# A change to a kernel

A Trainium2 kernel in raw Bass. Each change is traced through the code before it is run; then its result is given, and at the end why.

## The inputs

From the reference program:

~~~python
kernel_name = 'mk_gnn_preln_d4_gnn_r32_98f1df'
~~~

The reference program's inputs, by name, type and shape:

~~~text
x: float32 [50000, 64]
src: int32 [50000]
dst: int32 [50000]
edge_attr_64: float32 [50000, 64]
edge_weight: float32 [50000]
edge_weight1: float32 [50000, 1]
L0_gnn_W_f: float32 [192, 64]
L0_gnn_b_f: float32 [64]
L0_gnn_W_s: float32 [192, 64]
L0_gnn_b_s: float32 [64]
L1_gnn_W1: float32 [129, 64]
L1_gnn_b1: float32 [64]
L1_gnn_W2: float32 [64, 64]
L1_gnn_b2: float32 [64]
L2_gnn_W1l: float32 [64, 320]
L2_gnn_b1l: float32 [320]
L2_gnn_W1r: float32 [64, 320]
L2_gnn_b1r: float32 [320]
L2_gnn_att1: float32 [5, 64]
L2_gnn_bias1: float32 [64]
L2_gnn_W2l: float32 [64, 320]
L2_gnn_b2l: float32 [320]
L2_gnn_W2r: float32 [64, 320]
L2_gnn_b2r: float32 [320]
L2_gnn_att2: float32 [5, 64]
L2_gnn_bias2: float32 [64]
L2_gnn_Wfc: float32 [64, 64]
L2_gnn_bfc: float32 [64]
L3_gnn_W: float32 [64, 64]
L3_gnn_b: float32 [64]
L3_gnn_gamma: float32 [64]
L3_gnn_beta: float32 [64]
~~~

## The kernel

This version passes the check below. Parts that the changes do not touch are left out, as marked.

~~~python
from contextlib import ExitStack
import concourse.bass as bass
from concourse import mybir
F32 = mybir.dt.float32
BF16 = mybir.dt.bfloat16
I32 = mybir.dt.int32
ALU = mybir.AluOpType
ACT = mybir.ActivationFunctionType
AX = mybir.AxisListType
ds = bass.ds
P = 128
N = 50000
E = 50000
C = 64
H = 5
HC = H * C
TILES = 392
FULL = N // P
REST = N - FULL * P
BLK = 4
# ... lines 21 to 29 left out
GRP = 14
# ... lines 31 to 36 left out
SCAN_T = 25
SCAN_G = 16
SCAN_W = SCAN_G * P
SP_ROWS = SCAN_T * H
SLOPE = 0.2
# ... lines 42 to 47 left out
class Phase(ExitStack):
# ... lines 49 to 51 left out
    def sem(self, name):
        self.sems.append(self.nc.alloc_semaphore(name))
        return self.sems[-1]
# ... lines 55 to 59 left out
def wide(ap, axis, n):
    ap = ap.unsqueeze(axis)
    shape = list(ap.shape)
    shape[axis] = n
    return ap.broadcast_to(shape)
def loop(eng, n, body, peel=1):
    for j in range(peel):
        body(j, j == 0)
    with eng.Fori(peel, n) as i:
        body(i, False)
def need(eng, sem, count):
    if not (isinstance(count, int) and count <= 0):
        eng.wait_ge(sem, count)
class Chain:
    def __init__(self, eng, sem):
        self.eng, self.sem, self.n = eng, sem, 0
    def __call__(self, ins):
        self.n += 1
        ins.then_inc(self.sem, 1)
        self.eng.wait_ge(self.sem, self.n)
def build(nc, io, out):
    top = ExitStack()
    with top:
        def sb(name, shape, dt=F32, ctx=top):
            return ctx.enter_context(nc.sbuf_tensor(name, shape, dt))
        def dram(name, shape, dt=F32):
            return nc.dram_tensor(name, shape, dt, kind="Internal").ap()
        h_d = dram("h_d", (TILES * P, C))
# ... lines 88 to 90 left out
        x_d = dram("x_d", (TILES * P, C))
        al_d = dram("al_d", (4 * H, SCAN_T * SCAN_W))
        rest_d = dram("rest_d", (P, TILES + EXTRA, C))
        near_d = dram("near_d", (P, TILES + 1, C))
# ... lines 95 to 97 left out
        acc3 = acc[:, 0:(TILES + 1) * C].rearrange("p (b c) -> p b c", c=C)
        acc_h = acc[:, :].rearrange("p (b c) -> p b c", c=C + H)
        deg_in = sb("deg_in", [P, TILES + 1, 1])
        deg_out = sb("deg_out", [P, TILES])
# ... lines 102 to 115 left out
        eps = sb("eps", [P, 1])
# ... lines 117 to 161 left out
def setup(nc, io, S):
    acc, acc3, ident, ones, iota_n, iota_b = (S[k] for k in ("acc", "acc3", "ident", "ones", "iota_n", "iota_b"))
    dstf, rel, src_i, dst_i, gate = (S[k] for k in ("dstf", "rel", "src_i", "dst_i", "gate"))
    lo_i, extra_i, extra_n, extra_lo, eps, dst_d = (S[k] for k in ("lo_i", "extra_i", "extra_n", "extra_lo", "eps", "dst_d"))
    with Phase(nc) as ctx:
        def sb(name, shape, dt=F32):
            return ctx.enter_context(nc.sbuf_tensor(name, shape, dt))
        def sem(name):
            return ctx.sem((name))
# ... lines 171 to 184 left out
        square = sb("square", [P, TILES])
# ... lines 186 to 227 left out
        for g in range(2):
# ... lines 229 to 240 left out
            for s, side in enumerate("lr"):
                bias = w[f"L2_gnn_b{n}{side}"]
# ... lines 243 to 275 left out
        with nc.Block() as block:
            @block.sync
            def _(sp):
# ... lines 279 to 287 left out
                for b0 in range(0, FULL, 39):
                    sp.dma_start(acc3[:, b0:b0 + 39, :], io["x"][b0 * P:(b0 + 39) * P, :].rearrange("(b p) c -> p b c", p=P)).then_inc(s_x, 16)
                sp.dma_start(acc3[0:REST, FULL, :], io["x"][FULL * P:N, :]).then_inc(s_x, 16)
# ... lines 291 to 297 left out
                sp.dma_start(S["near_d"][:, TILES:TILES + 1, :], blank[:, :, 0:C]).then_inc(s_clean, 16)
# ... lines 299 to 305 left out
            def _(act):
                act.wait_ge(s_blank, 4)
                for dst, src in weights:
                    act.dma_start(dst, src).then_inc(s_weights, 16)
# ... lines 310 to 325 left out
            def _(dve):
# ... lines 327 to 330 left out
                nc.vector.memset(acc3[:, FULL:TILES + 1, :], 0.0).then_inc(s_blank, 1)
# ... lines 332 to 334 left out
                nc.vector.memset(eps[:, :], LN_EPS).then_inc(s_blank, 1)
# ... lines 336 to 371 left out
                chain(nc.vector.tensor_tensor(base[:, :], upto[:, :], more[:, :], ALU.subtract))
# ... lines 373 to 375 left out
                chain(nc.vector.tensor_tensor(hi[:, 0:TILES - 1], base[:, 1:TILES], base[:, 0:TILES - 1], ALU.subtract))
# ... lines 377 to 392 left out
                chain(nc.vector.scalar_tensor_tensor(out=upto[:, 0:EXTRA], in0=step[0:1, :], scalar=float(TILES), in1=a_of[0:1, :],
                                                     op0=ALU.add, op1=ALU.subtract))
# ... lines 395 to 406 left out
                for i in range(3):
                    chain(nc.vector.tensor_copy(cut_b[:, :], b0[:, :]))
                    chain(nc.vector.tensor_copy(cut[:, i, :], cut_b[:, :]))
                    chain(nc.vector.tensor_tensor(b0[:, :], b0[:, :], cut[:, i, :], ALU.subtract))
# ... lines 411 to 414 left out
                chain(nc.vector.tensor_copy(S["bias3"][:, :].rearrange("p (q c) -> p q c", q=2), wide(whole[:, :], 1, 2)))
                chain(nc.vector.tensor_reduce(bl_one[:, :], bl_col[:, :], AX.X, ALU.add))
                chain(nc.vector.scalar_tensor_tensor(out=S["gcol"][:, :], in0=bl_one[:, :], scalar=1.0 / H, in1=S["gcol"][:, :],
                                                     op0=ALU.mult, op1=ALU.add))
                for g in range(2):
                    chain(nc.vector.tensor_reduce(bl_sum[g][:, :], bl_row[g][:, :].rearrange("p (h c) -> p c h", h=H), AX.X, ALU.add))
                    chain(nc.vector.scalar_tensor_tensor(out=S["gbias"][g][:, :], in0=bl_sum[g][:, :], scalar=1.0 / H, in1=S["gbias"][g][:, :],
                                                         op0=ALU.mult, op1=ALU.add))
                for g in range(2):
# ... lines 424 to 431 left out
                    for to, of in ((0, 0), (2, 8), (4, 2), (6, 4), (8, 6)):
                        chain(nc.vector.tensor_reduce(S["acat"][g][:, NQ, to:to + 2], heads[:, of:of + 2, :], AX.X, ALU.add))
                    chain(nc.vector.tensor_tensor(att_h[g][:, 1, :], att_h[g][:, 1, :], att_h[g][:, 2, :], ALU.add))
                    chain(nc.vector.tensor_tensor(att_h[g][:, 1, :], att_h[g][:, 1, :], att_h[g][:, 0, :], ALU.mult))
                    chain(nc.vector.tensor_reduce(S["lin_b"][g][:, :], att_h[g][:, 1:2, :], AX.X, ALU.add))
# ... lines 437 to 440 left out
            def _(pe):
# ... lines 442 to 458 left out
                for n, left in enumerate((None, wide_diff)):
                    for c in range(4):
                        mm = nc.tensor.matmul(counted[:, n, :], ones[0:CT, :] if left is None else left[:, c, :], passed[:, c, :],
                                              start=(c == 0), stop=(c == 3))
                mm.then_inc(s_ends, 1)
                pe.wait_ge(s_rel, 1)
                for c in range(4):
# ... lines 466 to 492 stand in the diff
                if layer == 3:
# ... lines 494 to 578 stand in the diff
    with eng.Fori(0, (NB - LEAD) // UN) as i:
        for u in range(LEAD, LEAD + UN):
            body(i * UN + u, u, i)
def has(n, least):
    return not (isinstance(n, int) and n < least)
class NodeSums:
    def __init__(self, nc, S, ctx, name, width, more=None):
        self.nc, self.S, self.width, self.more = nc, S, width, more
        self.sums_to = S["acc_h"] if width == C + H else S["acc3"]
        self.hots = [ctx.enter_context(nc.sbuf_tensor(f"hot_{name}_{k}", [P, BLK, WIN * P], F32)) for k in range(2)]
        self.parts = [ctx.enter_context(nc.psum_tensor(f"part_{name}_{k}", [P, 2, WIN, MOVED], F32)) for k in range(2)]
        self.apart, self.hot_ready, self.summed, self.added = (ctx.sem(f"{n}_{name}") for n in ("apart", "hot_ready", "summed", "added"))
    def hot(self, act, n, k):
        need(act, self.summed, BLK * (n - 1))
        for t in range(BLK):
            ins = self.nc.scalar.activation(self.hots[k][:, t, :], self.S["iota_n"][:, :], ACT.Abs, scale=-1.0,
                                            bias=self.S["rel"][:, ds(n * BLK + t, 1)])
        ins.then_inc(self.apart, 1)
        act.wait_ge(self.apart, n + 1)
        self.nc.scalar.activation(self.hots[k][:, :, :], self.hots[k][:, :, :], ACT.Relu, scale=-1.0, bias=1.0).then_inc(self.hot_ready, 1)
# ... lines 599 to 611 left out
    def add(self, dve, n, los):
        for t in range(BLK):
# ... lines 614 to 618 left out
            ins = self.nc.vector.tensor_tensor(x, x, part[:, t % 2, :, 0:x.shape[2]], ALU.add)
            if self.more is not None:
                y = self.more[:, ds(los[t], WIN), :]
                ins = self.nc.vector.tensor_tensor(y, y, part[:, t % 2, :, C:self.width], ALU.add)
            ins.then_inc(self.added, 1)
class NearRows:
    def __init__(self, nc, S, ctx, name, table, z, z_used):
        self.nc, self.S, self.z, self.z_used = nc, S, z, z_used
        self.table = table
        def sb(n, shape, count, dt=F32):
            return [ctx.enter_context(nc.sbuf_tensor(f"{n}_{name}_{k}", shape, dt)) for k in range(count)]
# ... lines 630 to 642 left out
    def tiles(self, eng, i, row, most):
        return self.nc.values_load_multi_w_load_instructions(self.S["extra_i"][0:1, row, ds(i * RING - RING, RING)], engines=(eng.engine,),
                                                             min_val=0, max_val=most)[1]
    def fetch_rest(self, pool):
        def body(i):
            for k in range(RING):
                pool.wait_ge(self.left_ready[k], 2 * i)
                pool.wait_ge(self.rest_out[k], 16 * i)
                self.nc.gpsimd.tensor_tensor(self.spare[k][:, :], self.S["iota_p"][:, 0:1], self.S["iota_p"][:, 0:1], ALU.add).then_inc(self.asked[k], 1)
                self.nc.gpsimd.indirect_dma_start(out=self.rest[k], out_offset=None, in_=self.table[:, :],
                                                  in_offset=bass.IndirectOffsetOnAxis(ap=self.left[k][:, 0:1], axis=0)).then_inc(self.rest_in[k], 16)
        self.turns(pool, body)
    def mask_rest(self, dve):
        def body(i):
            a = self.tiles(dve, i, 0, TILES - 1)
# ... lines 658 to 669 left out
    def store_rest(self, sp):
        for k in range(RING):
            sp.sem_inc(self.rest_out[k], 16)
        def body(i):
            a = self.tiles(sp, i, 2, TILES + EXTRA - 1)
            for k in range(RING):
                sp.wait_ge(self.masked[k], i)
                sp.dma_start(self.S["rest_d"][:, ds(a[k], 1), :].rearrange("p a c -> p (a c)"), self.rest[k]).then_inc(self.rest_out[k], 16)
            for k in range(RING):
                sp.wait_ge(self.rest_out[k], 16 * i + 16)
# ... lines 680 to 689 left out
    def load(self, sp, n, u):
# ... lines 691 to 696 left out
        for t in range(BLK):
            sp.dma_start(self.near[k][:, t, :, :], self.S["near_d"][:, ds(los[t], WIN), :]).then_inc(self.near_in[k], 16)
# ... lines 699 to 701 left out
    def hot(self, dve, n, u, i):
        self.arrived(dve, u, i)
        need(dve, self.z_used, n - 1)
        for w in range(WIN):
            ins = self.nc.vector.tensor_scalar(self.hotT[u % 2][:, w, :], self.relb[u % RINGS][:, :], self.S["iota_p"][:, w:w + 1], None, ALU.is_equal)
        ins.then_inc(self.hotT_ready, 1)
# ... lines 708 to 732 left out
def gated_edges(nc, io, S):
    h_d, m_d, ident = S["h_d"], S["m_d"], S["ident"]
    m_rows = m_d.rearrange("(g b p) c -> g p b c", p=P, b=BLK)
    LAST_E = E - (NB - 1) * BLK * P
    with Phase(nc) as ctx:
        name = "e0"
        def sem(n):
            return ctx.sem(f"{n}_{name}")
        def ring(n, shape, count=RINGS):
            return [ctx.enter_context(nc.sbuf_tensor(f"{n}_{name}_{k}", shape, F32)) for k in range(count)]
        def ps(n, shape, count=2):
# ... lines 744 to 756 left out
        with nc.Block() as block:
            @block.gpsimd
            def _(pool):
                near.fetch_rest(pool)
                near.gather(pool, gathered)
# ... lines 762 to 826 left out
                def body(n, u, i):
                    turn(n, u, i)
                    if has(n, 2):
                        scatter(n - 2, u + UN - 2)
                    project(n, u)
# ... lines 832 to 835 left out
            def _(act):
# ... lines 837 to 843 left out
                def gates(n, u):
# ... lines 845 to 848 left out
                    nc.scalar.activation(by_half(ef[k]), pre[k][:, :, 0:2, 0:C], ACT.Exp, scale=-1.0).then_inc(f_step, 1)
                    act.wait_ge(s_step, 2 * n + 1)
                    nc.scalar.activation(ab[k][:, :, :], ab[k][:, :, :], ACT.Exp, scale=-1.0).then_inc(s_step, 1)
                    act.wait_ge(f_step, 2 * n + 1)
                    nc.scalar.activation(ef[k][:, :, :], ef[k][:, :, :], ACT.Ln, bias=1.0).then_inc(f_step, 1)
                    act.wait_ge(s_step, 2 * n + 2)
                    nc.scalar.activation(ln[k][:, :, :], ab[k][:, :, :], ACT.Ln, bias=1.0).then_inc(sg_ready, 1)
                    act.wait_ge(f_step, 2 * n + 2)
                    for t in range(BLK):
                        nc.scalar.activation(sg[k][:, t, :], ef[k][:, t, :], ACT.Exp, scale=-1.0,
                                             bias=S["gate"][:, ds(n * BLK + t, 1)]).then_inc(sg_ready, 1)
                def body(n, u, i):
                    copies(n, u)
                    if has(n, 1):
                        gates(n - 1, u + 1)
                        sums.hot(act, n - 1, (u + 1) % 2)
# ... lines 865 to 887 left out
                def body(n, u, i):
                    near.hot(dve, n, u, i)
                    if has(n, 4):
                        sums.add(dve, n - 4, sums.windows(dve, n - 4))
                    if has(n, 2):
                        message(n - 2, u)
                        finish_message(n - 2, u + UN - 2, i + (u - 2) // RINGS)
# ... lines 895 to 903 left out
def plain_edges(nc, io, S):
    h_d, m_d, ident = S["h_d"], S["m_d"], S["ident"]
# ... lines 906 to 908 left out
    with Phase(nc) as ctx:
        name = "e1"
        def sem(n):
            return ctx.sem(f"{n}_{name}")
        def ring(n, shape, count=RINGS, dt=F32):
            return [ctx.enter_context(nc.sbuf_tensor(f"{n}_{name}_{k}", shape, dt)) for k in range(count)]
        def one(n, shape, dt=F32):
            return ring(n, shape, 1, dt)[0]
        def ps(n, shape, count=2):
# ... lines 918 to 930 left out
        with nc.Block() as block:
            @block.gpsimd
            def _(pool):
                near.fetch_rest(pool)
                near.gather(pool, gathered)
# ... lines 936 to 1002 left out
                def body(n, u, i):
                    turn(n, u, i)
                    if has(n, 1):
                        second(n - 1, u + 1)
                        degrees(n - 1, u + 1)
                    if has(n, 2):
                        scatter(n - 2, u + UN - 2)
                    first_layer(n, u, i)
# ... lines 1011 to 1019 left out
            def _(act):
                def body(n, u, i):
# ... lines 1022 to 1029 left out
                    nc.scalar.activation(uT[k][:, :], uTp[k][:, :], ACT.Relu, bias=S["b1"][:, 0:1]).then_inc(uT_ready, 1)
# ... lines 1031 to 1033 left out
            def _(dve):
# ... lines 1035 to 1051 left out
                def digits(n, u):
                    need(dve, counted, n - 1)
                    for t in range(BLK):
                        at = ds(n * BLK + t, 1)
                        nc.vector.tensor_scalar(hot_lo[u % 2][:, t, :], S["iota_n"][:, 0:P], lof[:, at], None, ALU.is_equal)
                        ins = nc.vector.tensor_scalar(hot_hi[u % 2][:, t, :], S["iota_b"][:, :], hif[:, at], None, ALU.is_equal)
                    ins.then_inc(lo_hi, 1)
                def message(n, u, r):
                    dve.wait_ge(mp_ready, n + 1)
                    need(dve, m_out[u % RINGS], 16 * r)
                    nc.vector.tensor_tensor(m[u % RINGS][:, :, 0:C], mp[:, :, :], wide(S["b1b"][:, :], 1, BLK), ALU.add).then_inc(m_ready, 1)
                def body(n, u, i):
                    near.hot(dve, n, u, i)
                    digits(n, u)
                    if has(n, 1):
                        message(n - 1, u + UN - 1, i + (u - 1) // RINGS)
                    if has(n, 3):
                        sums.add(dve, n - 3, sums.windows(dve, n - 3))
# ... lines 1070 to 1076 left out
                nc.vector.tensor_copy(S["deg_out"][:, :], count[:, :])
# ... lines 1078 to 1098 left out
            def _(sp):
                def body(n, u, i):
                    k = u % RINGS
                    sp.wait_ge(gathered[k], 16 * BLK * (i + u // RINGS + 1))
                    sp.dma_start(m_rows[ds(n, 1)].rearrange("g p b c -> (g p) b c")[:, :, 0:C], z[k][:, :, 0:C]).then_inc(stored[k], 16)
                blocks(sp, body)
                for k in range(RINGS):
                    sp.wait_ge(stored[k], 16 * len(range(k, NB, RINGS)))
            @block.tensor
            def _(pe):
                pe.wait_ge(s_clear, 1)
                def body(n, u, i):
                    pe.wait_ge(gathered[u % RINGS], 16 * BLK * (i + u // RINGS + 1))
                    sums.multiply(pe, n, u % 2, z[u % RINGS])
                blocks(pe, body)
            @block.vector
            def _(dve):
                for k in range(RINGS):
                    nc.vector.memset(z[k][:, :, C:MOVED], 0.0)
                nc.vector.memset(S["acc"][:, :], 0.0).then_inc(s_clear, 1)
                dve.wait_ge(s_clear, 1)
                def body(n, u, i):
                    sums.add(dve, n, sums.windows(dve, n))
                blocks(dve, body)
            @block.scalar
            def _(act):
                def body(n, u, i):
                    sums.hot(act, n, u % 2)
                blocks(act, body)
def extra_pass(nc, S, which):
# ... lines 1129 to 1132 left out
    with Phase(nc) as ctx:
        name = f"r{which}"
        m = [ctx.enter_context(nc.sbuf_tensor(f"m_{name}_{k}", [P, width], F32)) for k in range(RING)]
        at = [ctx.enter_context(nc.sbuf_tensor(f"at_{name}_{k}", [P, 1], F32)) for k in range(RING)]
        hot = [ctx.enter_context(nc.sbuf_tensor(f"hot_{name}_{k}", [P, WIN * P], F32)) for k in range(RING)]
        part = [ctx.enter_context(nc.psum_tensor(f"part_{name}_{k}", [P, WIN, width], F32)) for k in range(RING)]
# ... lines 1139 to 1148 left out
        with nc.Block() as block:
            @block.sync
            def _(sp):
                for k in range(RING):
                    sp.sem_inc(summed[k], 1)
                def body(i):
                    a = load(sp, 0, i)
                    for k in range(RING):
                        sp.wait_ge(summed[k], i)
                        sp.dma_start(m[k][:, :], m_rows[ds(a[k], 1), :, 0:width].rearrange("a p c -> (a p) c")).then_inc(m_in[k], 16)
                all_turns(sp, body)
            @block.tensor
            def _(pe):
                def body(i):
                    for k in range(RING):
                        pe.wait_ge(hot_ready[k], i)
                        pe.wait_ge(m_in[k], 16 * i)
                        pe.wait_ge(added[k], i)
                        for w in range(WIN):
                            mm = nc.tensor.matmul(part[k][:, w, :], hot[k][:, w * P:(w + 1) * P], m[k][:, :], start=True, stop=True)
                        mm.then_inc(summed[k], 1)
                all_turns(pe, body)
            @block.vector
            def _(dve):
                for k in range(RING):
                    dve.sem_inc(added[k], 1)
                def body(i):
                    a, b = load(dve, 0, i), load(dve, 1, i)
                    for k in range(RING):
                        nc.vector.tensor_tensor(at[k][:, :], S["dstf"][:, ds(a[k], 1)], S["extra_lo"][:, ds(i * RING - RING + k, 1)],
                                                ALU.subtract).then_inc(at_ready[k], 1)
# ... lines 1180 to 1182 left out
                    for k in range(RING):
# ... lines 1184 to 1187 left out
                        ins = nc.vector.tensor_tensor(x, x, part[k][:, :, 0:x.shape[2]], ALU.add)
                        if more is not None:
                            y = more[:, ds(b[k], WIN), :]
                            ins = nc.vector.tensor_tensor(y, y, part[k][:, :, C:width], ALU.add)
                        ins.then_inc(added[k], 1)
                    dve.wait_ge(added[RING - 1], i + 1)
                all_turns(dve, body)
def attention_logits(nc, S, g):
    table = S["h_d"] if g == 0 else S["g_d"]
    ident, wcat, bcat, acat, lin_b = (S["ident"], *(S[n][g] for n in ("wcat", "bcat", "acat", "lin_b")))
    with Phase(nc) as ctx:
# ... lines 1199 to 1201 left out
        def sb(n, shape, count=2):
            return [ctx.enter_context(nc.sbuf_tensor(f"{n}_{name}_{k}", shape, F32)) for k in range(count)]
# ... lines 1204 to 1216 left out
        with nc.Block() as block:
            @block.gpsimd
            def _(pool):
                near.fetch_rest(pool)
                near.gather(pool, gathered)
# ... lines 1222 to 1277 left out
                def body(n, u, i):
                    turn(n, u, i)
                    if has(n, 1):
                        contract(n - 1, (u + 1) % 2)
                    project(n, u % 2)
# ... lines 1283 to 1286 left out
            def _(act):
                def body(n, u, i):
                    need(act, alp_ready, n - 1)
                    for q in range(3):
                        act.wait_ge(t_ready, NQ * n + q + 1)
                        nc.scalar.activation(leak[u % 2][:, q, :], tp[q][:, :], ACT.Relu, bias=bcat[:, 0, q:q + 1],
                                             scale=1.0 - SLOPE).then_inc(leak_ready, 1)
                    for side in range(2):
                        act.wait_ge(t_ready, NQ * n + 4 + side)
                        for q in range(2):
                            nc.scalar.activation(by_side(leak[u % 2][:, 3 + q, :])[:, side], tp[3 + side][:, q * 2 * P:(q + 1) * 2 * P].rearrange("p (r e) -> p r e", e=P),
                                                 ACT.Relu, bias=bcat[:, 0, 3 + q:4 + q], scale=1.0 - SLOPE).then_inc(leak_ready, 1)
# ... lines 1299 to 1313 left out
                def body(n, u, i):
                    near.hot(dve, n, u, i)
                    if has(n, 1):
                        take_rows(n - 1, u - 1, i)
# ... lines 1318 to 1321 left out
def softmax_stats(nc, S, g):
    acc, al, als, ident, ones, dst_d = S["acc"], S["al"], S["als"], S["ident"], S["ones"], S["dst_d"]
    R, W, T, G = SP_ROWS, SCAN_W, SCAN_T, SCAN_G
# ... lines 1325 to 1329 left out
        def sb(n, shape):
            return ctx.enter_context(nc.sbuf_tensor(f"{n}_{name}", shape, F32))
# ... lines 1332 to 1344 left out
            def _(sp):
                for off, dst in ((1, dst_own), (0, dst_prev), (2, dst_next)):
                    for h in range(H):
                        sp.dma_start(dst[h * T:(h + 1) * T, :], dst_d[off:off + T * W].rearrange("(t e) -> t e", e=W)).then_inc(s_in, 16)
                for part, (e, x) in enumerate(((lg, ls), (mx, pen_f))):
                    for to, h, at in ((e, 0, 0), (e, 2, 4), (e, 4, 6), (x, 0, 8), (x, 2, 2), (x, 4, 7)):
                        count = 1 if h == 4 else 2
                        sp.dma_start(to[h * T:(h + count) * T, :],
                                     S["al_d"][part * 2 * H + at:part * 2 * H + at + count, :].rearrange("h (t e) -> (h t) e", e=W)).then_inc(s_in, 16)
# ... lines 1354 to 1375 left out
            def _(act):
                act.wait_ge(s_e, 1)
                nc.scalar.activation(lg, lg, ACT.Exp).then_inc(s_a, 1)
                nc.scalar.activation(ls, ls, ACT.Exp).then_inc(s_a, 1)
# ... lines 1380 to 1443 left out
def attention_messages(nc, S, g):
# ... lines 1445 to 1448 left out
    with Phase(nc) as ctx:
        name = f"m{g}"
        def sem(n):
            return ctx.sem(f"{n}_{name}")
        def ring(n, shape, count=RINGS):
            return [ctx.enter_context(nc.sbuf_tensor(f"{n}_{name}_{k}", shape, F32)) for k in range(count)]
# ... lines 1455 to 1463 left out
        with nc.Block() as block:
# ... lines 1465 to 1473 left out
                def body(n, u, i):
                    load(n, u)
                    if has(n, RINGS - 1):
                        store(n - RINGS + 1, u + UN - RINGS + 1)
# ... lines 1478 to 1483 left out
            def _(pe):
                def project(n, u):
                    for q in range(2):
                        need(pe, weighted, 2 * n if q else 2 * n - 3)
                        for half in range(2):
                            rows = slice(half * C, (half + 1) * C)
# ... lines 1490 to 1497 left out
                def body(n, u, i):
                    pe.wait_ge(hs_in[u % RINGS], 16 * (i + u // RINGS + 1))
                    project(n, u)
                    if has(n, 2):
                        scatter(n - 2, u + UN - 2)
# ... lines 1503 to 1506 left out
            def _(act):
                def body(n, u, i):
                    sums.hot(act, n, u % 2)
                    need(act, sums.summed, BLK * (n - RINGS + 1))
                    need(act, m_out[u % RINGS], 16 * (i + u // RINGS))
                    nc.scalar.copy(m[u % RINGS][:, :, C:C + H], als[:, ds(n * BLK, BLK), :]).then_inc(als_in, 1)
                blocks(act, body)
            @block.vector
            def _(dve):
                nc.vector.memset(S["acc"][:, 0:HALF], 0.0).then_inc(s_clear, 1)
                dve.wait_ge(s_clear, 2)
                def weigh(n, u):
# ... lines 1519 to 1521 left out
                    for q in range(2):
                        dve.wait_ge(xl_ready, 2 * n + q + 1)
                        nc.vector.tensor_tensor(heads[:, 2 * q:2 * q + 2], xl[slot(u, q)][:, :, 0:HC].rearrange("p t (h c) -> p t h c", h=H),
                                                wide(al[:, ds(n * BLK + 2 * q, 2), :], 3, C), ALU.mult).then_inc(weighted, 1)
                def body(n, u, i):
                    weigh(n, u)
                    if has(n, 2):
                        sums.add(dve, n - 2, sums.windows(dve, n - 2))
# ... lines 1530 to 1544 left out
                    pool.wait_ge(step, 2 * n + 2)
                    need(pool, m_out[u % RINGS], 16 * r)
                    need(pool, sums.summed, BLK * (n - RINGS + 1))
                    nc.gpsimd.tensor_tensor(m[u % RINGS][:, :, 0:C], half_sum[k][:, :, 0, :], prod[k][:, :, 4 * C:5 * C], ALU.add).then_inc(m_ready, 1)
                def body(n, u, i):
                    add_heads(n, u, i + u // RINGS)
                blocks(pool, body)
def attention_nodes(nc, S, g):
# ... lines 1553 to 1559 stand in the diff
        name = f"a{g}"
        def sems(n):
            return [ctx.sem((f"{n}_{name}_{k}")) for k in range(RINGS)]
        def sem(n):
            return ctx.sem(f"{n}_{name}")
        def sb(n, shape, count=2):
            return [ctx.enter_context(nc.sbuf_tensor(f"{n}_{name}_{k}", shape, F32)) for k in range(count)]
        hn, xo, gout = (sb(n, [P, BLK, C], RINGS) for n in ("hn", "xo", "gout"))
# ... lines 1568 to 1573 left out
        hn_in, xo_in, g_out = sems("hn_in"), sems("xo_in"), sems("g_out")
# ... lines 1575 to 1579 left out
        wself = ctx.enter_context(nc.sbuf_tensor(f"wself_{name}", [P, TILES, H], F32))
        alone = ctx.enter_context(nc.sbuf_tensor(f"alone_{name}", [P, TILES], F32))
        def slot(u, q):
            return 2 if q else u % 2
        with nc.Block() as block:
            @block.sync
            def _(sp):
                def store(n, u):
                    sp.wait_ge(g_ready, n + 1)
                    sp.dma_start(g_rows[ds(n, 1)].rearrange("g p b c -> (g p) b c"), gout[u % RINGS][:, :, :]).then_inc(g_out[u % RINGS], 16)
                    sp.dma_start(S["near_d"][:, ds(n * BLK, BLK), :], gout[u % RINGS][:, :, :]).then_inc(g_out[u % RINGS], 16)
                def body(n, u, i):
                    k = u % RINGS
                    need(sp, hTp_ready, n - RINGS + 1)
# ... lines 1594 to 1600 stand in the diff
                if g == 0:
                    for n in range(NB - RINGS + 1, NB):
                        store(n, n)
                    for k in range(RINGS):
                        sp.wait_ge(g_out[k], 32 * len(range(k, NB, RINGS)))
            @block.tensor
            def _(pe):
                def turn(n, u, i):
# ... lines 1609 to 1615 left out
                def project(n, u):
                    pe.wait_ge(hT_ready, n + 1)
                    for q in range(2):
                        need(pe, weighted, 2 * n if q else 2 * n - 3)
                        for half in range(2):
                            rows = slice(half * C, (half + 1) * C)
# ... lines 1622 to 1636 left out
                def body(n, u, i):
                    turn(n, u, i)
                    if g == 1 and has(n, 3):
                        turn_back(n - 3, (u + 1) % 2)
                    if has(n, 1):
                        project(n - 1, u + 1)
                    if g == 1 and has(n, 3):
                        last_layer(n - 3, (u + 1) % 2)
# ... lines 1645 to 1654 left out
            def _(act):
# ... lines 1656 to 1661 left out
                def finish_g(n, u, r):
                    act.wait_ge(total_ready, n + 1)
                    need(act, g_out[u % RINGS], 32 * r)
                    nc.scalar.activation(gout[u % RINGS][:, :, :], total[u % 2][:, :, :], ACT.Relu).then_inc(g_ready, 1)
                def take_g(n, k):
                    act.wait_ge(gTp_ready, n + 1)
                    need(act, fcp_ready, n - 1)
                    nc.scalar.activation(gT[k][:, :], gTp[:, :], ACT.Relu, bias=S["gcol"][:, 0:1]).then_inc(gT_ready, 1)
                def body(n, u, i):
                    take_h(n, u % 2)
                    if g == 1 and has(n, 3):
                        take_g(n - 3, (u + 1) % 2)
                    if g == 0 and has(n, 2):
                        finish_g(n - 2, u + UN - 2, i + (u - 2) // RINGS)
# ... lines 1676 to 1682 left out
            def _(pool):
                def add_rest(n, k):
                    tiles = ds(n * BLK, BLK)
                    need(pool, total_ready, n - 1)
                    if g == 0:
                        nc.gpsimd.tensor_tensor(rest[k][:, :, :], acc_h[:, tiles, 0:C], wide(S["gbias"][0][:, :], 1, BLK), ALU.add).then_inc(based, 1)
                        pool.wait_ge(based, n + 1)
                    pool.wait_ge(weighted, 2 * n + 2)
                    here = rest[k][:, :, :] if g == 0 else acc_h[:, tiles, 0:C]
# ... lines 1692 to 1699 left out
                def body(n, u, i):
                    if g == 1:
                        k = u % RINGS
                        pool.wait_ge(xo_in[k], 16 * (i + u // RINGS + 1))
                        nc.gpsimd.tensor_tensor(xo[k][:, :, :], xo[k][:, :, :], wide(S["bfc"][:, :], 1, BLK), ALU.add).then_inc(xb_ready, 1)
                    add_rest(n, u % 2)
                    add_halves(n, u % 2)
                    if g == 1:
                        add_total(n, u % 2)
                blocks(pool, body)
            @block.vector
            def _(dve):
                nc.vector.tensor_scalar(alone[:, :], deg_in[:, 0:TILES, 0], 0.0, 1.0 / H, ALU.is_equal, ALU.mult).then_inc(s_self, 1)
                dve.wait_ge(s_self, 1)
                nc.vector.tensor_tensor(wself[:, :, :], acc_h[:, 0:TILES, C:C + H], wide(alone[:, :], 2, H), ALU.add).then_inc(s_self, 1)
                dve.wait_ge(s_self, 2)
                def weigh(n, u):
# ... lines 1717 to 1719 left out
                    for q in range(2):
                        dve.wait_ge(xl_ready, 2 * n + q + 1)
                        nc.vector.tensor_tensor(prod[k][:, 2 * q:2 * q + 2, :].rearrange("p t (h c) -> p t h c", h=H),
                                                xl[slot(u, q)][:, :, 0:HC].rearrange("p t (h c) -> p t h c", h=H),
                                                wide(wself[:, ds(n * BLK + 2 * q, 2), :], 3, C), ALU.mult).then_inc(weighted, 1)
# ... lines 1725 to 1732 left out
                def new_x(n, u):
                    dve.wait_ge(fcp_ready, n + 1)
                    dve.wait_ge(xb_ready, n + 1)
                    nc.vector.tensor_tensor(acc3[:, ds(n * BLK, BLK), :], fcp[:, :, :], xo[u % RINGS][:, :, :], ALU.add).then_inc(x_done, 1)
                def body(n, u, i):
                    weigh(n, u)
                    if g == 0 and has(n, 1):
                        add_total(n - 1, (u + 1) % 2)
                    if g == 1 and has(n, 2):
                        new_x(n - 2, u + UN - 2)
# ... lines 1743 to 1748 left out
def finish(nc, S, out):
    acc, acc3, deg_in, ident, x_d = S["acc"], S["acc3"], S["deg_in"], S["ident"], S["x_d"]
    wide3, bn = S["w3"], S["bn"]
    NB, W = PAIRS, 2 * BLK * C
    HALF = W
    LAST = N - (NB - 1) * 2 * W - W
    XG, XS, OR = 7, 3, 4
    x_rows = x_d.rearrange("(g h p i) c -> g p h (i c)", h=2 * XG, p=P, i=BLK)
    with Phase(nc) as ctx:
# ... lines 1758 to 1760 left out
        def sem(n):
            return ctx.sem((f"{n}_{name}"))
        def sb(n, shape, count=2):
            return [ctx.enter_context(nc.sbuf_tensor(f"{n}_{name}_{k}", shape, F32)) for k in range(count)]
# ... lines 1765 to 1769 left out
        total, mean, neg_mean, std, scale, shift, neg_scale, neg_shift = (col[:, i:i + 1] for i in range(8))
        fs, aT = sb("fs", [P, BLK, 2, C]), sb("aT", [P, W])
        y = sb("y", [P, W])
        sq, e, neg = y, aT, [f[:, :, :, :].rearrange("p t h c -> p (t h c)") for f in fs]
# ... lines 1774 to 1788 left out
        with nc.Block() as block:
            @block.sync
            def _(sp):
                for g in range(XS):
                    sp.dma_start(xin[g][:, :, :], x_rows[g]).then_inc(x_in[g], 16)
                for n in range(NB):
# ... lines 1795 to 1803 left out
                    if n % XG == XG - 1 and g < NB // XG:
                        sp.dma_start(xin[g % XS][:, :, :], x_rows[g]).then_inc(x_in[g % XS], 16)
# ... lines 1806 to 1808 left out
            def _(dve):
# ... lines 1810 to 1817 left out
                nc.vector.reciprocal(din[:, :], din[:, :]).then_inc(s_d, 1)
                dve.wait_ge(s_d, 3)
                for n in range(NB + 1):
                    k = n % 2
                    if n < NB:
                        if n >= 2:
                            dve.wait_ge(turned, n - 1)
                        tiles = slice(n * 2 * BLK, (n + 1) * 2 * BLK)
                        nc.vector.tensor_tensor(fs[k][:, :, :, :].rearrange("p t h c -> p h t c"),
                                                acc3[:, tiles, :].rearrange("p (h t) c -> p h t c", h=2),
                                                wide(din[:, tiles].rearrange("p (h t) -> p h t", h=2), 3, C), ALU.mult).then_inc(scaled, 1)
# ... lines 1829 to 1860 left out
                for n in range(NB):
# ... lines 1862 to 1864 left out
                    nc.vector.tensor_scalar(y[k][:, :], acc[:, n * W:(n + 1) * W], scale, shift, ALU.mult, ALU.add).then_inc(y_done, 1)
# ... lines 1866 to 1873 left out
            def _(act):
                act.wait_ge(s_d, 1)
                nc.scalar.activation(din[:, :], din[:, :], ACT.Sqrt).then_inc(s_d, 1)
# ... lines 1877 to 1889 left out
                nc.scalar.activation(std, tot[:, 1:2], ACT.Sqrt, bias=S["eps"][:, 0:1], scale=1.0 / N).then_inc(s_a, 1)
                act.wait_ge(s_sum, 4)
                for n in range(NB):
# ... lines 1893 to 1895 left out
                    nc.scalar.activation(neg[k][:, :], acc[:, n * W:(n + 1) * W], ACT.Relu, bias=neg_shift, scale=neg_scale).then_inc(neg_done, 1)
# ... lines 1897 to 1899 left out
                    nc.scalar.activation(e[k][:, :], neg[k][:, :], ACT.Exp, scale=-1.0).then_inc(e_done, 1)
# ... lines 1901 to 1948 left out
~~~

## The check

Each version is built for the chip and then run in the instruction-level simulator with its race detector on. The run must end, and the outputs must be finite and agree with the reference within bounds. A version can fail by a data race, a semaphore race, a deadlock, NaN or inf, wrong values, a read of memory that it has not written, or a refusal by the build. The simulator fills memory that was never written with NaN and refuses most reads of bytes that still belong to an earlier tile.

## Change 1, to the kernel above

~~~diff
--- before.py
+++ after.py
@@ -466,27 +466,30 @@
                     tr = nc.tensor.transpose(rel_rows[:, c, :], rel[:, c * CT:(c + 1) * CT], ident[:, :])
                 tr.then_inc(s_ends, 1)
 def node_pass(nc, S, layer):
-    acc3, h_d, x_d, eps, deg_out = S["acc3"], S["h_d"], S["x_d"], S["eps"], S["deg_out"]
-    groups = TILES // GRP
+    acc3, h_d, x_d, near_d, eps, deg_out = (S[k] for k in ("acc3", "h_d", "x_d", "near_d", "eps", "deg_out"))
+    G, DEEP = TILES // GRP, 4
+    TWO = 2 if layer == 3 else DEEP
     with Phase(nc) as ctx:
         def sem(name):
             return ctx.sem((f"{name}{layer}"))
-        def sb(name, shape):
-            return [ctx.enter_context(nc.sbuf_tensor(f"{name}{layer}_{k}", shape, F32)) for k in range(2)]
+        def sb(name, shape, deep=DEEP):
+            return [ctx.enter_context(nc.sbuf_tensor(f"{name}{layer}_{k}", shape, F32)) for k in range(deep)]
         mean, var, rstd = sb("mean", [P, GRP]), sb("var", [P, GRP]), sb("rstd", [P, GRP])
-        xc, sq, h, xs = (sb(n, [P, GRP, C]) for n in ("xc", "sq", "h", "xs"))
-        dsc = ctx.enter_context(nc.sbuf_tensor(f"dsc{layer}", [P, TILES], F32))
-        n_mean, n_cent, n_sq, n_var, n_std, n_norm, n_h, n_add, n_dg = (
-            [sem(f"{n}_{k}_") for k in range(2)]
-            for n in ("n_mean", "n_cent", "n_sq", "n_var", "n_std", "n_norm", "n_h", "n_add", "n_dg"))
-        n_out = [sem(f"n_out_{k}_") for k in range(2)]
-        n_rec = sem("n_rec")
+        xc, sq, h = (sb(n, [P, GRP, C]) for n in ("xc", "sq", "h"))
+        if layer == 3:
+            xs, hd = sb("xs", [P, GRP, C], TWO), sb("hd", [P, GRP, C], TWO)
+            dsc = ctx.enter_context(nc.sbuf_tensor(f"dsc{layer}", [P, TILES], F32))
+        n_sum, n_mean, n_cent, n_sq, n_var, n_std, n_inv, n_h, n_add, n_dg, n_rec = (
+            sem(n) for n in ("n_sum", "n_mean", "n_cent", "n_sq", "n_var", "n_std", "n_inv", "n_h", "n_add", "n_dg", "n_rec"))
+        n_out = [sem(f"n_out_{k}_") for k in range(TWO)]
+        outs = 48 if layer == 2 else 32
         h_rows = h_d.rearrange("(g b p) c -> g p b c", p=P, b=GRP)
-        near_d = S["near_d"]
-        outs = 16 * (1, 1, 2, 2)[layer] + (16 if layer < 3 else 0)
         x_rows = x_d.rearrange("(g b p) c -> g p b c", p=P, b=GRP)
+        x_parts = x_d.rearrange("(p b) c -> p b c", p=P)
         def bc(v):
-            return wide(v, 2, C)
+            return wide(v[:, :], 2, C)
+        def tiles(g):
+            return slice(g * GRP, (g + 1) * GRP)
         with nc.Block() as block:
             @block.vector
             def _(dve):
@@ -494,85 +497,101 @@
                     nc.vector.tensor_scalar(dsc[:, :], deg_out[:, :], 1.0, None, ALU.max).then_inc(n_rec, 1)
                     dve.wait_ge(n_rec, 2)
                     nc.vector.reciprocal(dsc[:, :], dsc[:, :]).then_inc(n_rec, 1)
-                    dve.wait_ge(n_rec, 3)
-                def body(j, first):
-                    for k in range(2):
-                        x = acc3[:, ds((2 * j + k) * GRP, GRP), :]
-                        nc.vector.tensor_reduce(mean[k][:, :], x, AX.X, ALU.add).then_inc(n_mean[k], 1)
-                    for k in range(2):
-                        x = acc3[:, ds((2 * j + k) * GRP, GRP), :]
-                        dve.wait_ge(n_mean[k], j * 2 + 1)
-                        nc.vector.tensor_scalar(mean[k][:, :], mean[k][:, :], 1.0 / C, None, ALU.mult).then_inc(n_mean[k], 1)
-                        dve.wait_ge(n_mean[k], j * 2 + 2)
-                        if not first:
-                            dve.wait_ge(n_h[k], j)
-                        nc.vector.tensor_tensor(xc[k][:, :, :], x, bc(mean[k][:, :]), ALU.subtract).then_inc(n_cent[k], 1)
-                    for k in range(2):
-                        dve.wait_ge(n_sq[k], j + 1)
-                        nc.vector.tensor_reduce(var[k][:, :], sq[k][:, :, :], AX.X, ALU.add).then_inc(n_var[k], 1)
-                    for k in range(2):
-                        dve.wait_ge(n_std[k], j + 1)
-                        nc.vector.reciprocal(rstd[k][:, :], rstd[k][:, :]).then_inc(n_norm[k], 1)
-                        dve.wait_ge(n_norm[k], j * 2 + 1)
-                        nc.vector.tensor_tensor(xc[k][:, :, :], xc[k][:, :, :], bc(rstd[k][:, :]), ALU.mult).then_inc(n_norm[k], 1)
-                    for k in range(2):
-                        x = acc3[:, ds((2 * j + k) * GRP, GRP), :]
-                        if layer == 0:
-                            dve.wait_ge(n_h[k], j + 1)
-                            nc.vector.tensor_tensor(x, x, h[k][:, :, :], ALU.add).then_inc(n_add[k], 1)
-                        if layer == 3:
-                            dve.wait_ge(n_h[k], j + 1)
-                            if not first:
-                                dve.wait_ge(n_out[k], 32 * j)
-                            nc.vector.tensor_tensor(xs[k][:, :, :], x, h[k][:, :, :], ALU.add).then_inc(n_add[k], 1)
-                            nc.vector.tensor_tensor(sq[k][:, :, :], h[k][:, :, :], bc(dsc[:, ds((2 * j + k) * GRP, GRP)]),
-                                                    ALU.mult).then_inc(n_dg[k], 1)
-                loop(dve, groups // 2, body)
+                def add_up(g):
+                    need(dve, n_cent, g - DEEP + 1)
+                    nc.vector.tensor_reduce(mean[g % DEEP][:, :], acc3[:, tiles(g), :], AX.X, ALU.add).then_inc(n_sum, 1)
+                def take_mean(g):
+                    dve.wait_ge(n_sum, g + 1)
+                    nc.vector.tensor_scalar(mean[g % DEEP][:, :], mean[g % DEEP][:, :], 1.0 / C, None, ALU.mult).then_inc(n_mean, 1)
+                def spread(g):
+                    dve.wait_ge(n_sq, g + 1)
+                    need(dve, n_std, g - DEEP + 1)
+                    nc.vector.tensor_reduce(var[g % DEEP][:, :], sq[g % DEEP][:, :, :], AX.X, ALU.add).then_inc(n_var, 1)
+                def normalise(g):
+                    k = g % DEEP
+                    dve.wait_ge(n_std, g + 1)
+                    nc.vector.reciprocal(rstd[k][:, :], rstd[k][:, :]).then_inc(n_inv, 1)
+                    if layer != 3:
+                        need(dve, n_out[k], outs * (g // DEEP))
+                    if layer in (0, 3):
+                        need(dve, n_add, g - DEEP + 1)
+                    if layer == 3:
+                        need(dve, n_dg, g - DEEP + 1)
+                    dve.wait_ge(n_inv, g + 1)
+                    nc.vector.scalar_tensor_tensor(out=h[k][:, :, :], in0=xc[k][:, :, :], scalar=0.0, in1=bc(rstd[k]),
+                                                   op0=ALU.max, op1=ALU.mult).then_inc(n_h, 1)
+                for g in range(G + 3):
+                    if g < G:
+                        add_up(g)
+                    if 2 <= g < G + 2:
+                        spread(g - 2)
+                    if g < G:
+                        take_mean(g)
+                    if g >= 3:
+                        normalise(g - 3)
+            @block.gpsimd
+            def _(pool):
+                def centre(g):
+                    pool.wait_ge(n_mean, g + 1)
+                    need(pool, n_h, g - DEEP + 1)
+                    nc.gpsimd.tensor_tensor(xc[g % DEEP][:, :, :], acc3[:, tiles(g), :], bc(mean[g % DEEP]), ALU.subtract).then_inc(n_cent, 1)
+                def add_h(g):
+                    k = g % DEEP
+                    pool.wait_ge(n_h, g + 1)
+                    x = acc3[:, tiles(g), :]
+                    if layer == 3:
+                        need(pool, n_out[g % TWO], outs * (g // TWO))
+                    nc.gpsimd.tensor_tensor(x if layer == 0 else xs[g % TWO][:, :, :], x, h[k][:, :, :], ALU.add).then_inc(n_add, 1)
+                for g in range(G + 4):
+                    if g < G:
+                        centre(g)
+                    if layer in (0, 3) and g >= 4:
+                        add_h(g - 4)
             @block.scalar
             def _(act):
                 if layer == 3:
                     act.wait_ge(n_rec, 1)
                     nc.scalar.activation(dsc[:, :], dsc[:, :], ACT.Sqrt).then_inc(n_rec, 1)
-                def body(j, first):
-                    for k in range(2):
-                        act.wait_ge(n_cent[k], j + 1)
-                        if layer == 3 and not first:
-                            act.wait_ge(n_out[k], 32 * j)
-                        nc.scalar.activation(sq[k][:, :, :], xc[k][:, :, :], ACT.Square).then_inc(n_sq[k], 1)
-                    for k in range(2):
-                        act.wait_ge(n_var[k], j + 1)
-                        if not first:
-                            act.wait_ge(n_norm[k], 2 * j)
-                        nc.scalar.activation(rstd[k][:, :], var[k][:, :], ACT.Sqrt, bias=eps[:, 0:1], scale=1.0 / C).then_inc(n_std[k], 1)
-                    for k in range(2):
-                        act.wait_ge(n_norm[k], 2 * j + 2)
-                        if not first:
-                            act.wait_ge(n_out[k], outs * j)
-                            if layer in (0, 3):
-                                act.wait_ge(n_add[k], j)
-                            if layer == 3:
-                                act.wait_ge(n_dg[k], j)
-                        nc.scalar.activation(h[k][:, :, :], xc[k][:, :, :], ACT.Relu).then_inc(n_h[k], 1)
-                loop(act, groups // 2, body)
+                def square(g):
+                    act.wait_ge(n_cent, g + 1)
+                    need(act, n_var, g - DEEP + 1)
+                    nc.scalar.activation(sq[g % DEEP][:, :, :], xc[g % DEEP][:, :, :], ACT.Square).then_inc(n_sq, 1)
+                def root(g):
+                    act.wait_ge(n_var, g + 1)
+                    need(act, n_h, g - DEEP + 1)
+                    nc.scalar.activation(rstd[g % DEEP][:, :], var[g % DEEP][:, :], ACT.Sqrt, bias=eps[:, 0:1], scale=1.0 / C).then_inc(n_std, 1)
+                def by_degree(g):
+                    k = g % DEEP
+                    act.wait_ge(n_h, g + 1)
+                    act.wait_ge(n_rec, 3)
+                    need(act, n_out[g % TWO], outs * (g // TWO))
+                    for b in range(GRP):
+                        ins = nc.scalar.activation(hd[g % TWO][:, b, :], h[k][:, b, :], ACT.Copy, scale=dsc[:, g * GRP + b:g * GRP + b + 1])
+                    ins.then_inc(n_dg, 1)
+                for g in range(G + 4):
+                    if g < G:
+                        square(g)
+                    if 1 <= g < G + 1:
+                        root(g - 1)
+                    if layer == 3 and g >= 4:
+                        by_degree(g - 4)
             @block.sync
             def _(sp):
-                def body(j, first):
-                    for k in range(2):
-                        g = 2 * j + k
-                        if layer == 3:
-                            sp.wait_ge(n_add[k], j + 1)
-                            sp.dma_start(x_rows[ds(g, 1)].rearrange("g p b c -> (g p) b c"), xs[k][:, :, :]).then_inc(n_out[k], 16)
-                            sp.wait_ge(n_dg[k], j + 1)
-                            sp.dma_start(h_rows[ds(g, 1)].rearrange("g p b c -> (g p) b c"), sq[k][:, :, :]).then_inc(n_out[k], 16)
-                        else:
-                            sp.wait_ge(n_h[k], j + 1)
-                            sp.dma_start(h_rows[ds(g, 1)].rearrange("g p b c -> (g p) b c"), h[k][:, :, :]).then_inc(n_out[k], 16)
-                            sp.dma_start(near_d[:, ds(g * GRP, GRP), :], h[k][:, :, :]).then_inc(n_out[k], 16)
-                            if layer == 2:
-                                sp.dma_start(x_rows[ds(g, 1)].rearrange("g p b c -> (g p) b c"), acc3[:, ds(g * GRP, GRP), :]).then_inc(n_out[k], 16)
-                loop(sp, groups // 2, body)
-                for k in range(2):
-                    sp.wait_ge(n_out[k], outs * (groups // 2))
+                for g in range(G):
+                    k, two = g % DEEP, g % TWO
+                    if layer == 3:
+                        sp.wait_ge(n_add, g + 1)
+                        sp.dma_start(x_rows[g], xs[two][:, :, :]).then_inc(n_out[two], 16)
+                        sp.wait_ge(n_dg, g + 1)
+                        sp.dma_start(h_rows[g], hd[two][:, :, :]).then_inc(n_out[two], 16)
+                    else:
+                        if layer == 2:
+                            sp.dma_start(x_parts[:, tiles(g), :], acc3[:, tiles(g), :]).then_inc(n_out[two], 16)
+                        sp.wait_ge(n_h, g + 1)
+                        sp.dma_start(h_rows[g], h[k][:, :, :]).then_inc(n_out[two], 16)
+                        sp.dma_start(near_d[:, tiles(g), :], h[k][:, :, :]).then_inc(n_out[two], 16)
+                for k in range(TWO):
+                    sp.wait_ge(n_out[k], outs * len(range(k, G, TWO)))
 def blocks(eng, body):
     for n in range(LEAD):
         body(n, n, 0)
@@ -1553,7 +1572,7 @@
     acc3, acc_h, deg_in, ident = S["acc3"], S["acc_h"], S["deg_in"], S["ident"]
     table = S["h_d"] if g == 0 else S["g_d"]
     rows_in = table.rearrange("(g b p) c -> g p b c", p=P, b=BLK)
-    x_rows = S["x_d"].rearrange("(g b p) c -> g p b c", p=P, b=BLK)
+    x_parts = S["x_d"].rearrange("(p b) c -> p b c", p=P)
     g_rows = S["g_d"].rearrange("(g b p) c -> g p b c", p=P, b=BLK)
     wl, wfc = S["wl"][g], S["wfc"]
     with Phase(nc) as ctx:
@@ -1594,7 +1613,7 @@
                     sp.dma_start(hn[k][:, :, :], rows_in[ds(n, 1)].rearrange("g p b c -> (g p) b c")).then_inc(hn_in[k], 16)
                     if g == 1:
                         need(sp, x_done, n - RINGS + 1)
-                        sp.dma_start(xo[k][:, :, :], x_rows[ds(n, 1)].rearrange("g p b c -> (g p) b c")).then_inc(xo_in[k], 16)
+                        sp.dma_start(xo[k][:, :, :], x_parts[:, ds(n * BLK, BLK), :]).then_inc(xo_in[k], 16)
                     elif has(n, RINGS - 1):
                         store(n - RINGS + 1, u + UN - RINGS + 1)
                 blocks(sp, body)
~~~

### Trace

1. Hunks in order.
 - node_pass header: `G, DEEP = TILES // GRP, 4` gives G=28. `TWO` is 2 for layer 3 and 4 otherwise. Rings mean, var, rstd, xc, sq and h become 4 deep. xs and hd (2 deep) and dsc exist for layer 3 only. Counters become single semaphores, except `n_out`, one per slot. `outs` is 48 for layer 2 and 32 otherwise. `x_parts` is a new row order of x_d.
 - Vector: add_up, spread, take_mean and normalise, skewed over `range(G + 3)`; the relu is fused into a scalar_tensor_tensor.
 - GpSimd: new block with centre and add_h.
 - Scalar: square, root, by_degree.
 - Sync: static loop; the layer 2 x store moves ahead of the n_h wait.
 - attention_nodes: xo is read through `x_parts`.

2. Values of the new arithmetic. The old chain was relu(xc*rstd). The new one is max(xc,0)*rstd, with rstd the reciprocal of a square root of variance plus eps, hence positive. The two are the same function. by_degree scales row b by `dsc[:, g*GRP+b]`, a [P,1] scale, over 14 rows. This matches the old broadcast product.

3. Operand legality. The GpSimd operands are acc3, mean, xc, h and xs, all SBUF; no PSUM is touched. `ACT.Copy` takes a per-partition scale. The scalar_tensor_tensor has two SBUF tensors starting at partition 0. Nothing is refused on the printed lines.

4. Space. Layers 0 to 2 use 3*4*3584 = 43,008 bytes of large rings against 28,672 before. Layer 3 adds 4*3584 = 14,336 for xs and hd. Growth is about 28 KiB at the peak. The resident tensors stand partly in omitted lines, so no total can be formed.

5. mean, var and rstd. At g=4, `need(dve, n_cent, 1)` covers centre(0) reading mean[0]. take_mean(4) waits n_sum 5. spread(4) waits n_sq 5 and n_std 1, so root(0) has read var[0]. root(4) waits n_h 1, so the final read of rstd[0] is over. In normalise, the reciprocal is followed by `dve.wait_ge(n_inv, g + 1)` before its result is used, as the Trainium skill's VectorE page requires for a same-engine read after write. At g=27 the same differences hold.

6. xc and sq. Could centre(4) overwrite xc[0] while square(0) reads it? centre(4) waits n_h 1. normalise(0) waited n_std 1, root(0) waited n_var 1, and spread(0) waited n_sq 1. That chain puts square(0) first. square(4) waits n_var 1 for sq[0].

7. acc3 in layer 0. add_h(g) writes tiles(g) after n_h g+1. That implies n_cent g+1, so centre(g) and add_up(g) have both read those tiles. Other groups use disjoint tiles.

8. Deadlock. Vector trip 7 runs add_up(7) (n_cent 4), spread(5) (n_sq 6), take_mean(7) and normalise(4) (n_std 5, and in layer 3 n_add 1 and n_dg 1).
 - n_add 1 comes on Pool trip 4, after centre(4), which needs n_mean 5 and n_h 1; both come from Vector trips 3 and 4.
 - n_dg 1 comes on Scalar trip 4, after root(3), which needs n_var 4 from Vector trip 5.
 - n_rec goes 1 (Vector), 2 (Scalar), 3 (Vector) before any main loop needs it.
 The last trips, normalise(27) on 30 and add_h(27) on 31, only look back. No cycle appears.

9. n_out in layer 3. add_h(2) waits n_out[0] >= 32, and the increments issued so far are x(0) and hd(0), exactly 32. x(2) is issued only after n_add 3, so after add_h(2) has passed that wait. When by_degree(2) waits for 32, x(2) may add to the count, but x(2) itself required 32 first. No substitute can release that wait early.

10. n_out in layers 0 and 1. normalise(4) waits n_out[0] >= 32, made of h(0) and near(0). Both next stores into slot 0 stand behind `sp.wait_ge(n_h, g + 1)` with g=4, so they follow that wait. The count is exact.

11. n_out in layer 2. Sync issues per group: x(g), `sp.wait_ge(n_h, g + 1)`, h(g), near(g), all on n_out[g % 4]. normalise(4) waits `need(dve, n_out[k], outs * (g // DEEP))`, so n_out[0] >= 48, intended as x(0), h(0), near(0). What stops x(4) from being issued before that wait passes? Sync reaches x(4) after `wait_ge(n_h, 4)` for group 3 and the issue of h(3) and near(3). n_h=4 comes from normalise(3), before normalise(4). Sync waits on no n_out inside the loop. x(4) reads acc3, which is ready throughout layer 2, and it is issued ahead of n_h 5. Nothing holds it back.

12. Consequence. n_out[0] can receive 16 each from x(0), h(0) and x(4), reaching 48 while near(0) still reads h[0]. The Trainium skill's DMA page says completion is not FIFO per issuing engine, and that two in-flight DMAs sharing one semaphore can let a wait pass early. So the same queue gives no closure. normalise(4) would then write h[0] under near(0). Middle trip: normalise(16) waits 192 on n_out[0], while x(16) is issuable after n_h 16 and can stand in for near(12). Last: normalise(27) waits 288 on n_out[3], with x(27) issuable after n_h 27. The old code issued x after n_h[k] >= j+1, which itself followed Scalar's n_out wait, so its count was exact.

13. Layout of x_d. Layer 2 writes row p*392+b through x_parts; attention_nodes reads the same `(p b)` view at tiles n*4 to n*4+3. Layer 3 still writes node order through `x_rows[g]`, as before. The final waits of layer 2 are 48*7 = 336 per slot, every increment counted, so the phase end is exact.

14. Weighing. Rings, values and layout hold. The one fault is the layer 2 wait on n_out: x(g+4) can satisfy it in place of h(g) or near(g). The substituted semaphore count is the primary fault, and the overwrite of h is its result. A race detector that follows orderings should report it whatever the simulated timing. Doubt remains over how it treats DMAs on one queue and over the unformed space total. The forecast is a semaphore race.

Verdict before the run: it fails with a semaphore race (chance of passing: 24 in 100).

### Result

The version failed with a semaphore race.

~~~text
SemaphoreRace: DVE (I-11980) waits for semaphore $111 n_out_0_2 >= 48, which can be met by SP (I-12489) (incremented it to 16), SP (I-12491) (incremented it to 32), SP (I-12492) (incremented it to 48) and also by SP (I-12491) (incremented it to 32), SP (I-12492) (incremented it to 48), SP (I-12505) (incremented it to 64): on hardware the wait may pass after either.
~~~

## Trying a fix

Steps 11 and 12 found it: `n_out_0_2` is slot 0 of layer 2, and DVE's wait for 48 is normalise(4). By the issue order, 12489, 12491, 12492 and 12505 are x(0), h(0), near(0) and x(4). Issuing x(4) only after n_h 5 makes the count exact.

~~~diff
--- before.py
+++ after.py
@@ -586,7 +586,7 @@
                         sp.dma_start(h_rows[g], hd[two][:, :, :]).then_inc(n_out[two], 16)
                     else:
+                        sp.wait_ge(n_h, g + 1)
                         if layer == 2:
                             sp.dma_start(x_parts[:, tiles(g), :], acc3[:, tiles(g), :]).then_inc(n_out[two], 16)
-                        sp.wait_ge(n_h, g + 1)
                         sp.dma_start(h_rows[g], h[k][:, :, :]).then_inc(n_out[two], 16)
                         sp.dma_start(near_d[:, tiles(g), :], h[k][:, :, :]).then_inc(n_out[two], 16)
~~~

Vector raises n_h to g+1 only after normalise(g) has passed its wait on `n_out`, so all three stores of group g now follow that wait. Each threshold, 48 per earlier turn of the slot, then has one possible set of increments, and the final 336 is unchanged. The moved wait needs nothing from x(g), so no cycle arises. Layer 3 keeps its exact counts. A later fault hidden by the first report is the remaining risk. Chance of passing: 88 in 100.

The patched version passed the check.

The run confirms that the race is gone and that the check finds no second fault behind it; the patched version was not run on a chip. The patch cures the fault: in layer 2 the next stores into a slot all follow the wait. It gives up issuing the x store ahead of the `n_h` wait; the data in acc3 would allow the earlier issue, and only the shared count forbids it. A separate semaphore for x, waited on at the phase end, was another place to mend.

## Why change 1 failed

The Trainium skill's DMA page gives the rule: completion is not FIFO per issuing engine, and increments of DMAs sharing one semaphore can fill each other's count. Before the change, the x store stood behind an `n_h` wait that itself followed Scalar's `n_out` wait. In the printed alternative x(0) is outstanding, which reads acc3. The 16 increments of each of these 128-partition stores come one from each engine, and the engines are not ordered against each other. Engines that run ahead can count x(4) while another engine has not yet read its share of h(0) or near(0), and normalise(4) then overwrites that source: harm on a chip, not run.

The trace in hindsight. The forecast was right. Steps 11 and 12 decided it. Step 11 holds, and so does step 12's conclusion that h[0] can be overwritten under near(0). Its example is false as counted: within one ring x(4)'s increment comes after near(0)'s read, so all 16 increments of x(4) cannot arrive while near(0) still reads. The early 48 on a chip is a mix, with x(4) counted on some engines and near(0) missing on others. The message names whole DMAs and leaves x(0) outstanding. The result settles both doubts of step 14: the build found space, and in judging this wait on a shared semaphore the checker does not take the increments of DMAs of one queue as landing in order. The allocation of acc and part of the resident tensors stand in omitted lines, so steps 3 and 4 could not settle legality and the space total from the page. The h overwrite is the effect of the same fault; the patched version does not have it.

To carry over. When a DMA is moved ahead of the wait that used to hold it back, recount every wait on the semaphore it increments. Check whether a DMA that such a wait does not count can be issued before the wait passes and stand in for an unfinished one. It is safe if it is ordered after the wait, or after the increments that the wait counts.
